# A change to a kernel

A Trainium2 kernel in raw Bass. Each change is traced through the code before it is run; then its result is given, and at the end why.

## The inputs

From the reference program:

~~~python
kernel_name = 'mk_macaron_d1_jaxref_r4_f9b17d'
~~~

The reference program's inputs, by name, type and shape:

~~~text
L0_attn_x: float32 [4, 512, 512]
L0_attn_Wq: float32 [2048, 512]
L0_attn_Wk: float32 [2048, 512]
L0_attn_Wv: float32 [2048, 512]
L0_attn_Wa: float32 [2048, 512]
L0_attn_ba: float32 [2048]
L0_attn_Wb: float32 [16, 512]
L0_attn_bb: float32 [16]
L0_attn_qconv_w: float32 [2048, 4]
L0_attn_qconv_b: float32 [2048]
L0_attn_kconv_w: float32 [2048, 4]
L0_attn_kconv_b: float32 [2048]
L0_attn_vconv_w: float32 [2048, 4]
L0_attn_vconv_b: float32 [2048]
L0_attn_Wg: float32 [2048, 512]
L0_attn_Wo: float32 [512, 2048]
L0_attn_ln_w: float32 [128]
L0_attn_ln_b: float32 [128]
L0_ffn_lut: float32 [16]
L0_ffn_gate_idx: int32 [1376, 512]
L0_ffn_up_idx: int32 [1376, 512]
L0_ffn_down_idx: int32 [512, 1376]
~~~

## The kernel

This version passes the check below. Parts that the changes do not touch are left out, as marked.

~~~python
from contextlib import ExitStack
import concourse.bass as bass
from concourse import mybir
F32 = mybir.dt.float32
BF16 = mybir.dt.bfloat16
I32 = mybir.dt.int32
ALU = mybir.AluOpType
ACT = mybir.ActivationFunctionType
AX = mybir.AxisListType
P = 128
B, T, HID = 4, 512, 512
TOK = B * T
H, D, K = 16, 128, 4
C = H * D
N = B * H
INTER, LUT = 1376, 16
KH = HID // P
OT = (INTER + P - 1) // P
OLAST = INTER - (OT - 1) * P
BLK = 512
NBLK = TOK // BLK
TT = BLK // P
EPS = 1e-5
S2 = 1.0 / D
CH = 16
SUP = 32
CPS = SUP // CH
NCH = T // CH
DH = 64
NP = N * D // DH
KW = 6 * CH
# ... lines 32 to 40 left out
class Steps:
    def __init__(self, sem, per, turn):
        self.sem, self.per, self.turn, self.n = sem, per, turn, 0
    def mark(self, ins):
        ins.then_inc(self.sem, 1)
        self.n += 1
        return self.n
    def wait(self, eng, n):
        eng.wait_ge(self.sem, self.turn * self.per + n)
    def end(self):
        assert self.n == self.per, (self.n, self.per)
class Space:
    def __init__(self, nc, ctx, tag):
        self.nc, self.ctx, self.tag = nc, ctx, tag
    def sb(self, name, shape, dt=F32):
        return self.ctx.enter_context(self.nc.sbuf_tensor(f"{self.tag}_{name}", shape, dt))
# ... lines 57 to 59 left out
    def sem(self, name):
        return self.ctx.enter_context(self.nc.semaphore(f"{self.tag}_{name}"))
    def sems(self, name, n):
        return [self.sem(f"{name}{j}") for j in range(n)]
def identity_step(pool, ident, sem):
    pool.memset(ident[:, :], 0.0).then_inc(sem, 1)
    pool.wait_ge(sem, 1)
    pool.affine_select(out=ident[:, :], in_=ident[:, :], compare_op=ALU.not_equal, fill=1.0, base=0,
                       pattern=[[-1, P]], channel_multiplier=1).then_inc(sem, 1)
def dequantise(nc, wg, wu, wd, lut, gate_idx, up_idx, down_idx, wg_d, wu_d, wd_d):
    with ExitStack() as ctx:
# ... lines 71 to 109 left out
        def _(act):
            for n, (m, src, dst) in enumerate(pieces):
# ... lines 112 to 117 left out
                act.activation(idxb[n % 2][:, 0:w], src, ACT.Copy).then_inc(cast_done, 1)
        @block.vector
        def _(dve):
            dve.wait_ge(lut_in, 16)
            for n, (m, src, dst) in enumerate(pieces):
                w = src.shape[1]
                dve.wait_ge(cast_done, n + 1)
                for k in range(LUT):
# ... lines 126 to 128 left out
                    if k == 0:
                        dve.tensor_scalar(dst, hot[0][:, 0:w], lut_sb[:, 0:1], None, ALU.mult).then_inc(acc_done, 1)
                    else:
                        dve.wait_ge(acc_done, LUT * n + k)
                        dve.scalar_tensor_tensor(dst, hot[k % 2][:, 0:w], lut_sb[:, k:k + 1], dst,
                                                 ALU.mult, ALU.add).then_inc(acc_done, 1)
def ffn(nc, tag, wg, wu, wd, src, dst, load=None):
    with ExitStack() as ctx:
        s_ = Space(nc, ctx, tag)
# ... lines 138 to 140 left out
        xnT = s_.sb("xnT", [P, KH, BLK])
        hT = s_.sb("hT", [P, OT, BLK])
        sil = [s_.sb(f"sil{j}", [P, BLK]) for j in range(2)]
        st = s_.sb("st", [P, TT, 6])
        mv = s_.sb("mv", [P, TT, 2])
        ve = s_.sb("ve", [P, TT])
        half = s_.sb("half", [P, TT])
        rstd = s_.sb("rstd", [P, TT])
        hold = s_.sb("hold", [P, 1])
        ident = s_.sb("ident", [P, P])
        tp = s_.ps("tp", 2)
        pg = s_.ps("pg", 2)
        pu = s_.ps("pu", 2)
        po = s_.ps("po", 2)
        w_in = s_.sem("w_in")
        ident_done = s_.sem("ident_done")
        half_done = s_.sem("half_done")
        x_in = s_.sems("x_in", 2)
        y_out = s_.sems("y_out", 2)
        stats = s_.sem("stats")
        rstd_done = s_.sem("rstd_done")
        xn_done = s_.sem("xn_done")
        tp_done = s_.sem("tp_done")
        tp_free = s_.sem("tp_free")
        gate_done = s_.sem("gate_done")
# ... lines 166 to 169 left out
        y_done = s_.sem("y_done")
        xv = src.rearrange("(b t p) h -> b p t h", t=TT, p=P)
        yv = dst.rearrange("(b t p) h -> b p t h", t=TT, p=P)
# ... lines 173 to 175 left out
        def _(sp):
            if load:
                for w, d in load:
                    sp.dma_start(w[:, :, :], d).then_inc(w_in, 16)
            with sp.Fori(0, NBLK // 2) as i:
                for u in range(2):
                    sp.wait_ge(y_out[u], i * 16)
                    sp.dma_start(x[u][:, :, :], xv[i * 2 + u]).then_inc(x_in[u], 16)
        @block.gpsimd
        def _(pool):
            identity_step(pool, ident, ident_done)
            pool.memset(half[:, :], -0.5).then_inc(half_done, 1)
            pool.wait_ge(half_done, 1)
            with pool.Fori(0, NBLK // 2) as i:
                for u in range(2):
                    pool.wait_ge(stats, (i * 2 + u + 1) * (2 * TT + 1))
                    pool.tensor_tensor(rstd[:, :], ve[:, :], half[:, :], ALU.pow).then_inc(rstd_done, 1)
                    pool.wait_ge(y_done, (i * 2 + u + 1) * TT)
                    pool.dma_start(yv[i * 2 + u], y[u][:, :, :]).then_inc(y_out[u], 16)
            for u in range(2):
                pool.wait_ge(y_out[u], 16 * NBLK // 2)
        @block.tensor
        def _(pe):
            pe.sem_inc(tp_free, BANKS)
            pe.sem_inc(h_done, BANKS)
            pe.wait_ge(ident_done, 2)
            if load:
                pe.wait_ge(w_in, 16 * len(load))
            with pe.Fori(0, NBLK // 2) as i:
                for u in range(2):
                    blk = i * 2 + u
                    pe.wait_ge(xn_done, (blk + 1) * TT)
                    for k in range(KH):
                        pe.wait_ge(tp_free, blk * KH + k + 1)
                        for t in range(TT):
                            last = pe.transpose(tp[k % 2][:, t * P:(t + 1) * P], xn[:, t, k * P:(k + 1) * P], ident[:, :])
                        last.then_inc(tp_done, 1)
                    pe.wait_ge(tp_free, blk * KH + KH + BANKS)
                    for o in range(OT):
# ... lines 215 to 217 left out
                        for k in range(KH):
                            last = pe.matmul(pg[bank][0:m, :], wg[:, k, o * P:o * P + m], xnT[:, k, :],
                                             start=(k == 0), stop=(k == KH - 1))
                        last.then_inc(gate_done, 1)
                        for k in range(KH):
                            last = pe.matmul(pu[bank][0:m, :], wu[:, k, o * P:o * P + m], xnT[:, k, :],
                                             start=(k == 0), stop=(k == KH - 1))
                        last.then_inc(up_done, 1)
                    pe.wait_ge(h_done, blk * OT + OT + BANKS)
                    for t in range(TT):
                        if t >= 2:
                            pe.wait_ge(y_done, blk * TT + t - 1)
                        else:
                            pe.wait_ge(y_done, blk * TT)
                        for o in range(OT):
                            m = P if o < OT - 1 else OLAST
                            last = pe.matmul(po[t % 2][:, :], hT[0:m, o, t * P:(t + 1) * P], wd[0:m, o, :],
                                             start=(o == 0), stop=(o == OT - 1))
                        last.then_inc(o_done, 1)
# ... lines 237 to 251 left out
        def _(dve):
            with dve.Fori(0, NBLK // 2) as i:
                for u in range(2):
# ... lines 255 to 268 left out
                    for t in range(TT):
                        dve.tensor_scalar(xn[:, t, :], x[u][:, t, :], mv[:, t, 0:1], rstd[:, t:t + 1],
                                          ALU.subtract, ALU.mult).then_inc(xn_done, 1)
                    for o in range(OT):
# ... lines 273 to 277 left out
                        dve.tensor_tensor(hT[0:m, o, :], sil[bank][0:m, :], pu[bank][0:m, :], ALU.mult).then_inc(h_done, 1)
                    for t in range(TT):
                        dve.wait_ge(o_done, blk * TT + t + 1)
                        dve.wait_ge(y_out[u], i * 16)
                        dve.scalar_tensor_tensor(y[u][:, t, :], po[t % 2][:, :], 0.5, x[u][:, t, :],
                                                 ALU.mult, ALU.add).then_inc(y_done, 1)
def decays(nc, x1, xnT_d, a_d, beta_d, Wa, ba, Wb, bb):
    with ExitStack() as ctx:
        s_ = Space(nc, ctx, "dc")
        x = [s_.sb(f"x{j}", [P, TT, HID]) for j in range(2)]
        xn = s_.sb("xn", [P, TT, HID])
        xnT = s_.sb("xnT", [P, KH, TOK])
        st = s_.sb("st", [P, TT, 6])
        mv = s_.sb("mv", [P, TT, 2])
        ve = s_.sb("ve", [P, TT])
        half = s_.sb("half", [P, TT])
        rstd = s_.sb("rstd", [P, TT])
        ident = s_.sb("ident", [P, P])
        wa = [s_.sb(f"wa{j}", [P, KH, BLK]) for j in range(2)]
        wb = s_.sb("wb", [P, KH, 2 * H])
        bab = s_.sb("bab", [P, C])
        bbc = s_.sb("bbc", [2 * H, 1])
        RA = 4
        sa = [s_.sb(f"sa{j}", [P, BLK]) for j in range(RA)]
        be = s_.sb("be", [2 * H, B, 2, T])
        tp = s_.ps("tp", 2)
        pa = s_.ps("pa", 4)
        ident_done = s_.sem("ident_done")
        half_done = s_.sem("half_done")
        x_in = s_.sems("x_in", 2)
        w_in = s_.sem("w_in")
        wa_in = s_.sems("wa_in", 2)
        stats = s_.sem("stats")
        rstd_done = s_.sem("rstd_done")
        xn_done = s_.sem("xn_done")
        tp_done = s_.sem("tp_done")
        tp_free = s_.sem("tp_free")
# ... lines 315 to 321 left out
        sig_done = s_.sem("sig_done")
        a_out = s_.sems("a_out", RA)
        xv = x1.rearrange("(b t p) h -> b p t h", t=TT, p=P)
        wav = Wa.rearrange("(k p) c -> p k c", p=P)
        NT = TOK // P
        CB = C // BLK
        block = ctx.enter_context(nc.Block())
        @block.sync
        def _(sp):
            sp.dma_start(x[0][:, :, :], xv[0]).then_inc(x_in[0], 16)
            sp.dma_start(x[1][:, :, :], xv[1]).then_inc(x_in[1], 16)
            sp.dma_start(wb[:, :, :], Wb.rearrange("(k p) c -> p k c", p=P)).then_inc(w_in, 16)
            sp.dma_start(bab[:, :], ba.rearrange("(o c) -> o c", o=1).broadcast_to([P, C])).then_inc(w_in, 16)
            sp.dma_start(bbc[:, :], bb.rearrange("(c o) -> c o", o=1)).then_inc(w_in, 16)
            for u in range(2):
                sp.dma_start(wa[u][:, :, :], wav[:, :, u * BLK:(u + 1) * BLK]).then_inc(wa_in[u], 16)
            for blk in range(2, NBLK):
                sp.wait_ge(xn_done, (blk - 1) * TT)
                sp.dma_start(x[blk % 2][:, :, :], xv[blk]).then_inc(x_in[blk % 2], 16)
            sp.wait_ge(tp_free, NBLK * KH + 2)
            sp.dma_start(xnT_d, xnT[:, :, :]).then_inc(xnT_out, 16)
            sp.wait_ge(nbeta_done, B)
            bv = beta_d.rearrange("(b q) c t -> q b c t", b=B)
            for b in range(B):
                sp.dma_start(bv[:, b, :, 0:T], be[:, b]).then_inc(beta_out, 16)
            for cb in range(CB):
# ... lines 348 to 351 left out
                with sp.Fori(0, NT // RA) as j:
                    for r in range(RA):
                        sp.wait_ge(sig_done, j * RA + (cb * NT + r + 1))
                        sp.dma_start(a_d[r * P:(r + 1) * P, j, cb * BLK:(cb + 1) * BLK], sa[r][:, :])\
                          .then_inc(a_out[r], 16)
            sp.wait_ge(xnT_out, 16)
            sp.wait_ge(beta_out, 16 * B)
            for r in range(RA):
                sp.wait_ge(a_out[r], 16 * CB * NT // RA)
        @block.gpsimd
        def _(pool):
            identity_step(pool, ident, ident_done)
            pool.memset(half[:, :], -0.5).then_inc(half_done, 1)
            pool.wait_ge(half_done, 1)
            for blk in range(NBLK):
                pool.wait_ge(stats, (blk + 1) * (2 * TT + 1))
                pool.tensor_tensor(rstd[:, :], ve[:, :], half[:, :], ALU.pow).then_inc(rstd_done, 1)
        @block.tensor
        def _(pe):
            pe.sem_inc(tp_free, 2)
            pe.sem_inc(sum_done, 4)
            pe.wait_ge(ident_done, 2)
            for blk in range(NBLK):
                pe.wait_ge(xn_done, (blk + 1) * TT)
                for k in range(KH):
                    pe.wait_ge(tp_free, blk * KH + k + 1)
                    for t in range(TT):
                        last = pe.transpose(tp[k % 2][:, t * P:(t + 1) * P], xn[:, t, k * P:(k + 1) * P], ident[:, :])
                    last.then_inc(tp_done, 1)
            pe.wait_ge(tp_free, NBLK * KH + 2)
            pe.wait_ge(w_in, 48)
            for b in range(B):
                if b >= 2:
                    pe.wait_ge(beta_done, b - 1)
                for k in range(KH):
                    last = pe.matmul(tp[b % 2][0:2 * H, :], wb[:, k, :], xnT[:, k, b * T:(b + 1) * T],
                                     start=(k == 0), stop=(k == KH - 1))
                last.then_inc(b_done, 1)
            with pe.Fori(0, CB // 2) as i:
                for u in range(2):
                    pe.wait_ge(wa_in[u], (i + 1) * 16)
                    for t in range(NT):
                        n = (i * 2 + u) * NT + t
                        pe.wait_ge(sum_done, n + 1)
                        for k in range(KH):
                            last = pe.matmul(pa[t % 4][:, :], xnT[:, k, t * P:(t + 1) * P], wa[u][:, k, :],
                                             start=(k == 0), stop=(k == KH - 1))
                        last.then_inc(pa_done, 1)
        @block.scalar
        def _(act):
            for blk in range(NBLK):
                for k in range(KH):
                    act.wait_ge(tp_done, blk * KH + k + 1)
                    act.activation(xnT[:, k, blk * BLK:(blk + 1) * BLK], tp[k % 2][:, :], ACT.Copy).then_inc(tp_free, 1)
            act.wait_ge(w_in, 48)
            for b in range(B):
                act.wait_ge(b_done, b + 1)
                act.activation(be[:, b, 0, :], tp[b % 2][0:2 * H, :], ACT.Sigmoid, bias=bbc[:, 0:1]).then_inc(beta_done, 1)
# ... lines 410 to 417 left out
        def _(dve):
            for blk in range(NBLK):
# ... lines 420 to 423 left out
                steps.wait(dve, n)
                for t in range(TT):
                    m = steps.mark(dve.bn_aggr(mv[:, t, :], st[:, t, :]))
                steps.wait(dve, m)
                steps.mark(dve.tensor_scalar(ve[:, :], mv[:, :, 1], EPS, None, ALU.add))
                steps.end()
                dve.wait_ge(rstd_done, blk + 1)
                if blk:
                    dve.wait_ge(tp_done, blk * KH)
                for t in range(TT):
                    dve.tensor_scalar(xn[:, t, :], x[blk % 2][:, t, :], mv[:, t, 0:1], rstd[:, t:t + 1],
                                      ALU.subtract, ALU.mult).then_inc(xn_done, 1)
            dve.wait_ge(w_in, 48)
            for cb in range(CB):
                with dve.Fori(0, NT // RA) as j:
                    for r in range(RA):
                        dve.wait_ge(pa_done, j * RA + (cb * NT + r + 1))
                        dve.wait_ge(a_out[r], (j + cb * (NT // RA)) * 16)
                        dve.tensor_tensor(sa[r][:, :], pa[r][:, :], bab[:, cb * BLK:(cb + 1) * BLK], ALU.add)\
                           .then_inc(sum_done, 1)
def heads(nc, xnT_d, kq_d, kt_d, v_d, Wqkv, conv):
    with ExitStack() as ctx:
        s_ = Space(nc, ctx, "hd")
        xnT = s_.sb("xnT", [P, KH, TOK])
# ... lines 448 to 450 left out
        ident = s_.sb("ident", [P, P])
        R = 4
        yr = [s_.sb(f"y{j}", [P, T]) for j in range(R)]
        kq = [[s_.sb(f"kq{u}{b}", [P, T, 2]) for b in range(B)] for u in range(2)]
        vr = [s_.sb(f"v{b}", [P, T]) for b in range(B)]
        tr = [s_.sb(f"t{j}", [P, TT, P]) for j in range(B)]
        kp = [s_.sb(f"kp{j}", [P, 3, TT, P], BF16) for j in range(B)]
        kr = [s_.sb(f"kr{j}", [P, TT, P]) for j in range(2)]
        pp = s_.ps("pp", R)
        pt = s_.ps("pt", 2)
        ident_done = s_.sem("ident_done")
        x_in = s_.sem("x_in")
        w_in = s_.sems("w_in", 2)
        cw_in = s_.sem("cw_in")
        cwh_done = s_.sem("cwh_done")
        proj_done = s_.sem("proj_done")
        conv_open = s_.sem("conv_open")
        taps = s_.sem("taps")
        conv_done = s_.sem("conv_done")
# ... lines 470 to 476 left out
        kq_out = [s_.sems(f"kq_out{u}", B) for u in range(2)]
        v_out = s_.sems("v_out", B)
        k_out = s_.sems("k_out", B)
# ... lines 480 to 497 left out
        def _(sp):
            for b in range(B):
                sp.dma_start(xnT[:, :, b * T:(b + 1) * T], xnT_d[:, :, b * T:(b + 1) * T]).then_inc(x_in, 16)
            with sp.Fori(0, H // 2) as i:
                for n in range(NU + LAG_EV):
                    if n < NU and UNITS[n][1] == 2:
                        u, m, b = UNITS[n]
                        sp.wait_ge(silu_done, i * NU + n + 1)
                        sp.dma_start(kq_d[:, b * H + i * 2 + u, 0:T, :], kq[u][b][:, :, :]).then_inc(kq_out[u][b], 16)
                    if n - LAG_K3 in nth and UNITS[n - LAG_K3][1] == 0:
                        u, m, b = UNITS[n - LAG_K3]
                        sp.wait_ge(k3_done, i * NKV + u * B + b + 1)
                        for part in range(3):
                            dst = kt_d[part, 0:T, b, :].rearrange("(t p) (i c) -> i p t c", p=P, c=2 * D)[i]
                            sp.dma_start(dst[:, :, u * D:(u + 1) * D], kp[b][:, part, :, :]).then_inc(k_out[b], 16)
            for b in range(B):
                for u in range(2):
                    sp.wait_ge(kq_out[u][b], 16 * (H // 2))
                sp.wait_ge(k_out[b], 48 * H)
        @block.gpsimd
        def _(pool):
            identity_step(pool, ident, ident_done)
            pool.dma_start(cw[:, :, :, :], conv.rearrange("h p m k -> p h m k")).then_inc(cw_in, 16)
            with pool.Fori(0, H // 2) as i:
                for u in range(2):
                    pool.wait_ge(proj_done, i * NU)
                    pool.dma_start(w[u][:, :, :, :], Wqkv[i * 2 + u]).then_inc(w_in[u], 16)
                for u in range(2):
                    for b in range(B):
                        pool.wait_ge(v_free, i * NKV + u * B + b + 1)
                        dst = v_d[0:T, b, :].rearrange("(t p) (h c) -> h p t c", p=P, c=D)
                        pool.dma_start(dst[i * 2 + u], tr[b][:, :, :]).then_inc(v_out[b], 16)
            for b in range(B):
                pool.wait_ge(v_out[b], 16 * H)
        @block.tensor
        def _(pe):
            pe.sem_inc(conv_done, R)
            pe.wait_ge(ident_done, 2)
            pe.wait_ge(x_in, 16 * B)
            with pe.Fori(0, H // 2) as i:
                for n in range(NU):
                    u, m, b = UNITS[n]
                    if m == 0 and b == 0:
                        pe.wait_ge(w_in[u], (i + 1) * 16)
                    pe.wait_ge(conv_done, i * NU + n + 1)
                    for k in range(KH):
                        last = pe.matmul(pp[n % R][:, :], w[u][:, m, k, :], xnT[:, k, b * T:(b + 1) * T],
                                         start=(k == 0), stop=(k == KH - 1))
                    last.then_inc(proj_done, 1)
                    if n - LAG_TR in nth:
# ... lines 548 to 550 left out
                        for t in range(TT):
                            last = pe.transpose(pt[j % 2][:, t * P:(t + 1) * P],
                                                result(n - LAG_TR)[:, t * P:(t + 1) * P], ident[:, :])
                        last.then_inc(tr_done, 1)
        @block.scalar
        def _(act):
# ... lines 557 to 565 left out
            with act.Fori(0, H // 2) as i:
                for n in range(NU):
                    u, m, b = UNITS[n]
                    if m == 0 and b == 0:
                        act.wait_ge(conv_done, i * NU + R)
                        act.activation(cwh[u][:, :, :], cw[:, bass.ds(i * 2 + u, 1), :, :].rearrange("p o m k -> p (o m) k"),
                                       ACT.Copy).then_inc(cwh_done, 1)
# ... lines 573 to 596 left out
        def _(dve):
            with dve.Fori(0, H // 2) as i:
                for n in range(NU):
# ... lines 600 to 602 left out
                    for j in range(1, K):
                        ins = dve.scalar_tensor_tensor(y[:, j:T], p[:, 0:T - j], cwh[u][:, m, K - 1 - j:K - j],
# ... lines 605 to 620 left out
def scan(nc, kq_d, kt_d, v_d, a_d, beta_d, g_d, z_d, w_d, o_d):
    with ExitStack() as ctx:
        s_ = Space(nc, ctx, "sc")
# ... lines 624 to 633 left out
        g2 = [s_.sb(f"g2{j}", [P, CH + 1, 2, CH]) for j in range(2)]
        z = s_.sb("z", [P, CH, 2, DH])
        zq = s_.sb("zq", [P, CH, DH])
        base = s_.sb("base", [P, CH, DH])
        pk = s_.sb("pk", [P, CH, DH])
        hist = s_.sb("hist", [P, CH * (CH + 1) // 2, DH])
# ... lines 640 to 653 left out
        kq_in = s_.sems("kq_in", 2)
        kt_in = s_.sem("kt_in")
        a_in = s_.sems("a_in", 2)
        g2_in = s_.sems("g2_in", 2)
        g_done = s_.sem("g_done")
        gs_done = s_.sem("gs_done")
        gs_out = s_.sems("gs_out", 2)
        z_done = s_.sem("z_done")
        zs_done = s_.sem("zs_done")
        z_out = s_.sems("z_out", 4)
        z_in = s_.sem("z_in")
        w_out = s_.sems("w_out", 3)
# ... lines 666 to 669 left out
        o_out = s_.sem("o_out")
        step = s_.sem("step")
        w_in = s_.sem("w_in")
# ... lines 673 to 676 left out
        S_dec = s_.sem("S_dec")
        S_done = s_.sem("S_done")
        LOOP = 8
        TURNS = NCH // LOOP
        GB = N * SUP // SBLK
# ... lines 682 to 691 stand in the diff
        ov_d = o_d.rearrange("t b (q d) -> (b q) t d", d=DH)
        block = ctx.enter_context(nc.Block())
        def load_chunk(sp, u, t0):
            sp.dma_start(av[u][:, :, :], av_d[:, bass.ds(t0, CH), :]).then_inc(a_in[u], 16)
            sp.dma_start(vv[u][:, :, :], vv_d[:, bass.ds(t0, CH), :]).then_inc(a_in[u], 16)
            sp.dma_start(bt[u][:, :, :], beta_d[:, :, bass.ds(t0, CH)]).then_inc(a_in[u], 16)
        def load_kt(sp, t0):
            for r, parts in STACK:
                for part in range(parts):
                    lo = r + part * CH
                    sp.dma_start(kt[lo:lo + CH, :, :].rearrange("s n d -> s (n d)"),
                                 kt_d[part, bass.ds(t0, CH)].rearrange("t b c -> t (b c)")).then_inc(kt_in, 16)
        def load_g(sp, u, par, j):
            for half in range(2):
                for q in range(2):
                    src = gdv[par, j * CH:(j + 1) * CH, q, :, j * CH:(j + 1) * CH].rearrange("t n s -> n t s")
                    dst = g2[u][half:P:2, q:q + CH, 1 - q, :]
                    sp.dma_start(dst, src).then_inc(g2_in[u], 16)
        @block.sync
        def _(sp):
            sp.dma_start(kq[0][:, :, :, :], kq_d[:, :, 0:SUP, :]).then_inc(kq_in[0], 16)
            load_chunk(sp, 0, 0)
            sp.dma_start(kq_d[:, :, T:T + SUP, :], kq_d[:, :, 0:SUP, :]).then_inc(pad_done, 16)
            for d in (a_d, v_d):
                sp.dma_start(d[T:T + CH], d[0:CH]).then_inc(pad_done, 16)
            sp.dma_start(beta_d[:, :, T:T + CH], beta_d[:, :, 0:CH]).then_inc(pad_done, 16)
# ... lines 718 to 725 left out
            with sp.Fori(0, TURNS) as i:
                for cc in range(LOOP):
# ... lines 728 to 745 left out
                    if j == CPS - 1:
# ... lines 747 to 752 left out
                        for m in range(2):
                            sp.wait_ge(gs_out[m], (i * SPT + cc // CPS + 2) * (16 * GB // 2))
                        load_g(sp, nu, (cc // CPS + 1) % 2, 0)
                    for part in range(3):
                        if part < 2:
                            sp.wait_ge(wp_done, c * 2 + (part + 1))
                        else:
                            sp.wait_ge(step, c * STEP + (W_END + 2))
                        sp.dma_start(w_d[part * CH:(part + 1) * CH, :].rearrange("s (p d) -> p s d", d=DH),
                                     wp[:, part, :, :]).then_inc(w_out[part], 16)
                    for part, (r, copies) in enumerate(STACK):
                        sp.wait_ge(w_out[part], c * 16 + 16)
                        for lo in range(r, r + copies * CH, CH):
                            sp.dma_start(wt[lo:lo + CH, :, :].rearrange("s n d -> s (n d)"),
                                         w_d[part * CH:(part + 1) * CH, :]).then_inc(w_in, 16)
# ... lines 768 to 773 left out
        def _(act):
            def g_banks(sup):
                for m in range(GB):
                    act.wait_ge(g_done, sup * GB + m + 1)
                    act.wait_ge(gs_out[m % 2], sup * (16 * GB // 2) + 16 * (m // 2))
                    act.activation(gs[m % 2][:, :], pG[m % 2][0:2 * SUP, :], ACT.Copy).then_inc(gs_done, 1)
            g_banks(0)
            with act.Fori(0, TURNS) as i:
                for cc in range(LOOP):
                    c = i * LOOP + cc
                    if cc % CPS == CPS - 1:
# ... lines 785 to 795 stand in the diff
                    act.wait_ge(step, c * STEP + W_END)
                    act.wait_ge(w_out[0], c * 16)
                    act.activation(wp[:, 0, :, :], w_at(CH - 1), ACT.Copy).then_inc(wp_done, 1)
                    act.wait_ge(step, c * STEP + (W_END + 1))
                    act.wait_ge(w_out[1], c * 16)
                    act.activation(wp[:, 1, :, :], pk[:, :, :], ACT.Copy).then_inc(wp_done, 1)
                    q_terms(CH - 2)
                    q_terms(CH - 1)
                    for m in range(NSB):
# ... lines 805 to 808 left out
                        act.activation(za[32 * q:32 * q + 32, mm * NPB:(mm + 1) * NPB, :].rearrange("p n d -> p (n d)"),
                                       pz[m % 2][0:32, :], ACT.Copy).then_inc(zs_done, 1)
# ... lines 811 to 815 left out
        def _(pe):
            def g_banks(sup, par):
                for m in range(GB):
# ... lines 819 to 822 left out
                    for n in range(GN):
                        x = kq[par][:, m * GN + n, :, :]
                        last = pe.matmul(pG[m % 2][0:2 * SUP, n * SUP:(n + 1) * SUP], x.rearrange("p t a -> p (t a)"), x[:, :, 0],
                                         start=True, stop=True)
                    last.then_inc(g_done, 1)
# ... lines 828 to 831 left out
            with pe.Fori(0, TURNS) as i:
                for cc in range(LOOP):
# ... lines 834 to 849 left out
                    def update(m):
                        if m >= 2:
                            pe.wait_ge(S_done, c * NSB + m - 1)
                        for n in range(NPB):
                            nn = m * NPB + n
                            last = pe.matmul(pU[m % 2][:, n * D:(n + 1) * D], kt[0:KW, nn, :], wt[0:KW, nn, :],
                                             start=True, stop=True)
                        last.then_inc(U_done, 1)
                    def project(m):
                        pe.wait_ge(S_done, c * NSB + m + 1)
                        if m >= 2:
                            pe.wait_ge(zs_done, (c + 1) * NSB + m - 1)
                        else:
                            pe.wait_ge(zs_done, (c + 1) * NSB)
                        for n in range(NPB):
                            nn = m * NPB + n
                            last = pe.matmul(pz[m % 2][0:32, n * D:(n + 1) * D],
                                             kq[par1][:, nn, j1 * CH:(j1 + 1) * CH, :].rearrange("p t a -> p (t a)"), S[:, nn, :],
                                             start=True, stop=True)
                        last.then_inc(z_done, 1)
# ... lines 870 to 929 left out
        def _(dve):
            dve.wait_ge(start, 5)
            with dve.Fori(0, TURNS) as i:
                for cc in range(LOOP):
# ... lines 934 to 938 left out
                    n = st.mark(dve.tensor_tensor(pk[:, :, :], z[:, :, 0, :], nbA[:, :, :], ALU.mult))
                    st.wait(dve, n)
                    n = st.mark(dve.tensor_tensor(base[:, :, :], pk[:, :, :], vv[u][:, :, :], ALU.add))
                    dve.wait_ge(g2_in[u], (i * 4 + cc // 2 + 1) * 64)
                    for t in range(CH):
                        w = w_at(t)
                        if t:
                            st.wait(dve, n)
                            st.mark(dve.tensor_tensor(w[:, 0:t, :], w_at(t - 1), mid(av[u][:, t, :], 1, t), ALU.mult))
                            st.wait(dve, red)
                            n = st.mark(dve.scalar_tensor_tensor(w[:, t, :], rk[:, :], bt[u][:, 1, t:t + 1], base[:, t, :],
                                                                 ALU.mult, ALU.add))
                        st.wait(dve, n)
                        if t < CH - 1:
                            dst = pk[:, 0:t + 1, :] if t else rk[:, :].unsqueeze(1)
                            red = st.mark(dve.tensor_tensor(dst, w, mid(g2[u][:, t + 1, 1, 0:t + 1], 2, DH), ALU.mult))
                            if t:
                                st.wait(dve, red)
                                red = st.mark(dve.tensor_reduce(rk[:, :], pk[:, 0:t + 1, :].rearrange("p s d -> p d s"),
                                                                AX.X, ALU.add))
                    assert st.n == W_END
                    def bank(m):
                        return S[:, m * NPB:(m + 1) * NPB, :].rearrange("p n d -> p (n d)")
                    def decay(banks):
                        for m in banks:
                            dve.wait_ge(A_done, c * NSB + m + 1)
                            dve.tensor_tensor(bank(m), bank(m), pA[m % 2][:, :], ALU.mult).then_inc(S_dec, 1)
                    decay(range(0, 2))
                    dve.wait_ge(wp_done, c * 2 + 1)
                    st.mark(dve.tensor_tensor(pk[:, :, :], w_at(CH - 1), wp[:, 0, :, :], ALU.subtract))
                    decay(range(2, 4))
                    dve.wait_ge(wp_done, c * 2 + 2)
                    dve.wait_ge(w_out[2], c * 16)
                    st.mark(dve.tensor_tensor(wp[:, 2, :, :], pk[:, :, :], wp[:, 1, :, :], ALU.subtract))
# ... lines 973 to 987 stand in the diff
    with ExitStack() as ctx:
        s_ = Space(nc, ctx, "ao")
        wg = s_.sb("wg", [P, KH, C])
# ... lines 991 to 997 stand in the diff
        st = s_.sb("st", [P, H, 6])
        mv = s_.sb("mv", [P, H, 2])
        ve = s_.sb("ve", [P, H])
        half = s_.sb("half", [P, H])
# ... lines 1002 to 1015 stand in the diff
        rstd_done = s_.sem("rstd_done")
        on_done = s_.sem("on_done")
        g_done = s_.sem("g_done")
        t_done = s_.sem("t_done")
        sig_done = s_.sem("sig_done")
        aff_done = s_.sem("aff_done")
        gated = s_.sem("gated")
        p_done = s_.sem("p_done")
        y_done = s_.sem("y_done")
        y_out = s_.sem("y_out")
        ov = o_d.rearrange("(t p) b c -> b p t c", p=P)
        xv = x1.rearrange("(b t p) h -> b p t h", t=TT, p=P)
        yv = x2.rearrange("(b t p) h -> b p t h", t=TT, p=P)
        STATS = 2 * H + 1
# ... lines 1030 to 1048 stand in the diff
            pool.memset(half[:, :], -0.5).then_inc(half_done, 1)
            pool.wait_ge(half_done, 1)
            with pool.Fori(0, B) as b:
                for t in range(TT):
                    pool.wait_ge(stats, (b * TT + t + 1) * STATS)
                    pool.tensor_tensor(rstd[:, :], ve[:, :], half[:, :], ALU.pow).then_inc(rstd_done, 1)
                pool.wait_ge(y_done, b * TT + TT)
                pool.dma_start(yv[b], x[:, :, :]).then_inc(y_out, 16)
# ... lines 1057 to 1131 stand in the diff
        return nc.dram_tensor(name, tuple(shape), dt, kind="Internal").ap()
    ffn_d = [scratch(n + "_d", s) for n, s in ffn_w]
    x1, x2 = scratch("x1_d", [TOK, HID]), scratch("x2_d", [TOK, HID])
    xnT_d = scratch("xnT_d", [P, KH, TOK])
    a_d, v_d = (scratch(n, [T + CH, B, C]) for n in ("a_d", "v_d"))
    kt_d = scratch("kt_d", [3, T, B, C], BF16)
    o_d = scratch("o_d", [T, B, C])
    beta_d = scratch("beta_d", [NP, 2, T + CH])
    kq_d = scratch("kq_d", [P, N, T + SUP, 2])
    z_d = scratch("z_d", [4, 2 * CH, N * D // 4])
    w_d = scratch("w_d", [3 * CH, N * D], BF16)
# ... lines 1143 to 1146 left out
    def first(wg, wu, wd):
        dequantise(nc, wg, wu, wd, t["lut"], t["gate_idx"], t["up_idx"], t["down_idx"], *ffn_d)
        ffn(nc, "f1", wg, wu, wd, t["x"], x1)
    def second(wg, wu, wd):
        ffn(nc, "f2", wg, wu, wd, x2, t["out"], load=list(zip((wg, wu, wd), ffn_d)))
    with_weights("m1", first)
    decays(nc, x1, xnT_d, a_d, beta_d, t["Wa"], t["ba"], t["Wb"], t["bb"])
    heads(nc, xnT_d, kq_d, kt_d, v_d, t["Wqkv"], t["conv"])
    scan(nc, kq_d, kt_d, v_d, a_d, beta_d, g_d, z_d, w_d, o_d)
    attn_out(nc, x1, xnT_d, o_d, x2, t["Wg"], t["Wo"], t["ln_w"], t["ln_b"])
    with_weights("m2", second)
def kernel(**inputs):
# ... lines 1159 to 1162 left out
    per_head = lambda W: W.reshape(H, D, KH, P).transpose(0, 3, 2, 1)
# ... lines 1164 to 1181 left out
~~~

## The check

Each version is built for the chip and then run in the instruction-level simulator with its race detector on. The run must end, and the outputs must be finite and agree with the reference within bounds. A version can fail by a data race, a semaphore race, a deadlock, NaN or inf, wrong values, a read of memory that it has not written, or a refusal by the build. The simulator fills memory that was never written with NaN and refuses most reads of bytes that still belong to an earlier tile.

## Change 1, to the kernel above

~~~diff
--- before.py
+++ after.py
@@ -682,10 +682,12 @@
         GN = SBLK // SUP
         PREP = CH + 7
         W_END = 3 + 4 * (CH - 2) + 2
-        STEP = W_END + 2 + CH - 1
+        STEP = W_END + 2 + CH
         SPT = LOOP // CPS
+        def terms(t):
+            return hist[:, t * (t + 1) // 2:(t + 1) * (t + 2) // 2, :]
         def w_at(t):
-            return hist[:, t * (t + 1) // 2:(t + 1) * (t + 2) // 2, :] if t else base[:, 0:1, :]
+            return terms(t) if t else base[:, 0:1, :]
         gdv = g_d
         av_d = a_d.rearrange("t b (q d) -> (b q) t d", d=DH)
         vv_d = v_d.rearrange("t b (q d) -> (b q) t d", d=DH)
@@ -785,11 +787,9 @@
                         g_banks(i * SPT + cc // CPS + 1)
                     def q_terms(t):
                         for x in range(t + 1):
-                            dst = w_at(t)[:, x, :] if t else o[:, 0, :]
-                            ins = act.activation(dst, w_at(t)[:, x, :], ACT.Copy, scale=g2[cc % 2][:, t + 1, 0, x:x + 1])
+                            ins = act.activation(terms(t)[:, x, :], w_at(t)[:, x, :], ACT.Copy, scale=g2[cc % 2][:, t + 1, 0, x:x + 1])
                         ins.then_inc(pq_done, 1)
                     act.wait_ge(g2_in[cc % 2], (i * 4 + cc // 2 + 1) * 64)
-                    act.wait_ge(o_out, c * 16)
                     for t in range(CH - 2):
                         act.wait_ge(step, c * STEP + 4 * t + 4)
                         q_terms(t)
@@ -973,15 +973,16 @@
                     decay(range(4, NSB))
                     def q_sum(t):
                         dve.wait_ge(pq_done, c * CH + t + 1)
-                        st.mark(dve.tensor_reduce(o[:, t, :], w_at(t).rearrange("p s d -> p d s"), AX.X, ALU.add))
-                    BETWEEN = 12
+                        st.mark(dve.tensor_reduce(o[:, t, :], terms(t).rearrange("p s d -> p d s"), AX.X, ALU.add))
+                    BETWEEN = 13
+                    dve.wait_ge(o_out, c * 16)
                     for m in range(NSB):
                         dve.wait_ge(U_done, c * NSB + m + 1)
                         dve.wait_ge(S_dec, c * NSB + m + 1)
                         dve.tensor_tensor(bank(m), bank(m), pU[m % 2][:, :], ALU.add).then_inc(S_done, 1)
                         if m < BETWEEN:
-                            q_sum(m + 1)
-                    for t in range(BETWEEN + 1, CH):
+                            q_sum(m)
+                    for t in range(BETWEEN, CH):
                         q_sum(t)
                     st.end()
 def attn_out(nc, x1, xnT_d, o_d, x2, Wg, Wo, ln_w, ln_b):
@@ -991,7 +992,7 @@
         wo = s_.sb("wo", [P, H, HID])
         lnw = s_.sb("lnw", [P, 1])
         lnb = s_.sb("lnb", [P, 1])
-        o = [s_.sb(f"o{j}", [P, TT, C]) for j in range(2)]
+        o = s_.sb("o", [P, TT, C])
         oT = s_.sb("oT", [P, H, T])
         xnT = s_.sb("xnT", [P, KH, T])
         x = s_.sb("x", [P, TT, HID])
@@ -1002,14 +1003,16 @@
         rstd = s_.sb("rstd", [P, H])
         hold = s_.sb("hold", [P, 1])
         ident = s_.sb("ident", [P, P])
-        gg = [s_.sb(f"g{j}", [P, T]) for j in range(2)]
+        gg = s_.sb("g", [P, H, T])
         pg = s_.ps("pg", 2)
         pt = s_.ps("pt", 2)
         po = s_.ps("po", 2)
         ident_done = s_.sem("ident_done")
         half_done = s_.sem("half_done")
-        w_in = s_.sem("w_in")
-        o_in = s_.sems("o_in", 2)
+        ln_in = s_.sem("ln_in")
+        wg_in = s_.sem("wg_in")
+        wo_in = s_.sem("wo_in")
+        o_in = s_.sem("o_in")
         xT_in = s_.sem("xT_in")
         x_in = s_.sem("x_in")
         stats = s_.sem("stats")
@@ -1030,19 +1033,25 @@
         block = ctx.enter_context(nc.Block())
         @block.sync
         def _(sp):
-            sp.dma_start(lnw[:, :], ln_w.rearrange("(c o) -> c o", o=1)).then_inc(w_in, 16)
-            sp.dma_start(lnb[:, :], ln_b.rearrange("(c o) -> c o", o=1)).then_inc(w_in, 16)
-            sp.dma_start(wg[:, :, :], Wg.rearrange("(k p) c -> p k c", p=P)).then_inc(w_in, 16)
-            sp.dma_start(wo[:, :, :], Wo.rearrange("(k p) c -> p k c", p=P)).then_inc(w_in, 16)
-            with sp.Fori(0, B // 2) as i:
-                for u in range(2):
-                    b = i * 2 + u
-                    sp.wait_ge(t_done, i * (2 * H))
-                    sp.dma_start(o[u][:, :, :], ov[b]).then_inc(o_in[u], 16)
-                    sp.wait_ge(g_done, b * H)
-                    sp.dma_start(xnT[:, :, :], xnT_d[:, :, bass.ds(b * T, T)]).then_inc(xT_in, 16)
-                    sp.wait_ge(y_out, b * 16)
-                    sp.dma_start(x[:, :, :], xv[b]).then_inc(x_in, 16)
+            sp.dma_start(o[:, 0, :], o_d[0:P, 0, :]).then_inc(o_in, 16)
+            sp.dma_start(xnT[:, :, :], xnT_d[:, :, 0:T]).then_inc(xT_in, 16)
+            wgv = Wg.rearrange("(k p) c -> p k c", p=P)
+            for q in range(TT):
+                sp.dma_start(wg[:, :, q * C // TT:(q + 1) * C // TT], wgv[:, :, q * C // TT:(q + 1) * C // TT])\
+                  .then_inc(wg_in, 16)
+                if q:
+                    sp.dma_start(o[:, q, :], o_d[q * P:(q + 1) * P, 0, :]).then_inc(o_in, 16)
+            sp.dma_start(lnw[:, :], ln_w.rearrange("(c o) -> c o", o=1)).then_inc(ln_in, 16)
+            sp.dma_start(lnb[:, :], ln_b.rearrange("(c o) -> c o", o=1)).then_inc(ln_in, 16)
+            sp.dma_start(x[:, :, :], xv[0]).then_inc(x_in, 16)
+            sp.dma_start(wo[:, :, :], Wo.rearrange("(k p) c -> p k c", p=P)).then_inc(wo_in, 16)
+            with sp.Fori(1, B) as b:
+                sp.wait_ge(g_done, b * H)
+                sp.dma_start(xnT[:, :, :], xnT_d[:, :, bass.ds(b * T, T)]).then_inc(xT_in, 16)
+                sp.wait_ge(t_done, b * H)
+                sp.dma_start(o[:, :, :], ov[b]).then_inc(o_in, 16 * TT)
+                sp.wait_ge(y_out, b * 16)
+                sp.dma_start(x[:, :, :], xv[b]).then_inc(x_in, 16)
         @block.gpsimd
         def _(pool):
             identity_step(pool, ident, ident_done)
@@ -1057,75 +1066,94 @@
             pool.wait_ge(y_out, 16 * B)
         @block.tensor
         def _(pe):
-            pe.sem_inc(gated, 2)
+            def gates(b, waits):
+                for h in range(H):
+                    if waits and h % TT == 0:
+                        pe.wait_ge(wg_in, 16 * (h // TT + 1))
+                    pe.wait_ge(sig_done, b * H + h + 1)
+                    for k in range(KH):
+                        last = pe.matmul(pg[h % 2][:, :], wg[:, k, h * D:(h + 1) * D], xnT[:, k, :],
+                                         start=(k == 0), stop=(k == KH - 1))
+                    last.then_inc(g_done, 1)
+            def project(b):
+                pe.wait_ge(on_done, (b * TT + TT) * H)
+                for h in range(H):
+                    pe.wait_ge(aff_done, b * H + h + 1)
+                    for t in range(TT):
+                        last = pe.transpose(pt[h % 2][:, t * P:(t + 1) * P], o[:, t, h * D:(h + 1) * D], ident[:, :])
+                    last.then_inc(t_done, 1)
+                pe.wait_ge(gated, b * H + H)
+                for t in range(TT):
+                    if t >= 2:
+                        pe.wait_ge(y_done, b * TT + t - 1)
+                    else:
+                        pe.wait_ge(y_done, b * TT)
+                    for h in range(H):
+                        last = pe.matmul(po[t % 2][:, :], oT[:, h, t * P:(t + 1) * P], wo[:, h, :],
+                                         start=(h == 0), stop=(h == H - 1))
+                    last.then_inc(p_done, 1)
+            pe.sem_inc(sig_done, 2)
+            pe.sem_inc(aff_done, 2)
             pe.wait_ge(ident_done, 2)
-            pe.wait_ge(w_in, 64)
-            with pe.Fori(0, B // 2) as i:
-                for u in range(2):
-                    b = i * 2 + u
-                    pe.wait_ge(xT_in, b * 16 + 16)
-                    pe.wait_ge(on_done, (b * TT + TT) * H)
-                    for h in range(H):
-                        pe.wait_ge(gated, b * H + h + 1)
-                        for k in range(KH):
-                            last = pe.matmul(pg[h % 2][:, :], wg[:, k, h * D:(h + 1) * D], xnT[:, k, :],
-                                             start=(k == 0), stop=(k == KH - 1))
-                        last.then_inc(g_done, 1)
-                        for t in range(TT):
-                            last = pe.transpose(pt[h % 2][:, t * P:(t + 1) * P], o[u][:, t, h * D:(h + 1) * D], ident[:, :])
-                        last.then_inc(t_done, 1)
-                    pe.wait_ge(gated, b * H + H + 2)
-                    for t in range(TT):
-                        if t >= 2:
-                            pe.wait_ge(y_done, b * TT + t - 1)
-                        else:
-                            pe.wait_ge(y_done, b * TT)
-                        for h in range(H):
-                            last = pe.matmul(po[t % 2][:, :], oT[:, h, t * P:(t + 1) * P], wo[:, h, :],
-                                             start=(h == 0), stop=(h == H - 1))
-                        last.then_inc(p_done, 1)
+            pe.wait_ge(xT_in, 16)
+            gates(0, True)
+            pe.wait_ge(wo_in, 16)
+            with pe.Fori(0, B - 1) as b:
+                project(b)
+                pe.wait_ge(xT_in, b * 16 + 32)
+                gates(b + 1, False)
+            project(B - 1)
         @block.scalar
         def _(act):
-            act.wait_ge(w_in, 64)
+            act.wait_ge(ln_in, 32)
             with act.Fori(0, B) as b:
                 for h in range(H):
                     act.wait_ge(g_done, b * H + h + 1)
-                    act.wait_ge(gated, b * H + h + 1)
-                    act.activation(gg[h % 2][:, :], pg[h % 2][:, :], ACT.Sigmoid).then_inc(sig_done, 1)
+                    act.wait_ge(gated, b * H)
+                    act.activation(gg[:, h, :], pg[h % 2][:, :], ACT.Sigmoid).then_inc(sig_done, 1)
+                for h in range(H):
                     act.wait_ge(t_done, b * H + h + 1)
                     act.wait_ge(p_done, b * TT)
                     act.activation(oT[:, h, :], pt[h % 2][:, :], ACT.Identity, bias=lnb[:, 0:1], scale=lnw[:, 0:1])\
                        .then_inc(aff_done, 1)
         @block.vector
         def _(dve):
-            with dve.Fori(0, B // 2) as i:
-                for u in range(2):
-                    b = i * 2 + u
-                    dve.wait_ge(o_in[u], i * 16 + 16)
-                    for t in range(TT):
-                        s = Steps(stats, STATS, b * TT + t)
-                        for h in range(H):
-                            n = s.mark(dve.bn_stats(st[:, h, :], o[u][:, t, h * D:(h + 1) * D]))
-                        s.wait(dve, n)
-                        dve.memset(hold[:, :], 0.0)
-                        for h in range(H):
-                            n = s.mark(dve.bn_aggr(mv[:, h, :], st[:, h, :]))
-                        s.wait(dve, n)
-                        s.mark(dve.tensor_scalar(ve[:, :], mv[:, :, 1], EPS / S2, None, ALU.add))
-                        s.end()
-                        dve.wait_ge(rstd_done, b * TT + t + 1)
-                        for h in range(H):
-                            blk = o[u][:, t, h * D:(h + 1) * D]
-                            dve.tensor_scalar(blk, blk, mv[:, h, 0:1], rstd[:, h:h + 1], ALU.subtract, ALU.mult)\
-                               .then_inc(on_done, 1)
-                    for h in range(H):
-                        dve.wait_ge(sig_done, b * H + h + 1)
-                        dve.wait_ge(aff_done, b * H + h + 1)
-                        dve.tensor_tensor(oT[:, h, :], oT[:, h, :], gg[h % 2][:, :], ALU.mult).then_inc(gated, 1)
-                    dve.wait_ge(x_in, b * 16 + 16)
-                    for t in range(TT):
-                        dve.wait_ge(p_done, b * TT + t + 1)
-                        dve.tensor_tensor(x[:, t, :], x[:, t, :], po[t % 2][:, :], ALU.add).then_inc(y_done, 1)
+            def normalise(b, t):
+                s = Steps(stats, STATS, b * TT + t)
+                for h in range(H):
+                    n = s.mark(dve.bn_stats(st[:, h, :], o[:, t, h * D:(h + 1) * D]))
+                s.wait(dve, n)
+                dve.memset(hold[:, :], 0.0)
+                for h in range(H):
+                    n = s.mark(dve.bn_aggr(mv[:, h, :], st[:, h, :]))
+                s.wait(dve, n)
+                s.mark(dve.tensor_scalar(ve[:, :], mv[:, :, 1], EPS / S2, None, ALU.add))
+                s.end()
+                dve.wait_ge(rstd_done, b * TT + t + 1)
+                for h in range(H):
+                    blk = o[:, t, h * D:(h + 1) * D]
+                    dve.tensor_scalar(blk, blk, mv[:, h, 0:1], rstd[:, h:h + 1], ALU.subtract, ALU.mult)\
+                       .then_inc(on_done, 1)
+            def gate(b):
+                for h in range(H):
+                    dve.wait_ge(aff_done, b * H + h + 3)
+                    dve.tensor_tensor(oT[:, h, :], oT[:, h, :], gg[:, h, :], ALU.mult).then_inc(gated, 1)
+                dve.wait_ge(x_in, b * 16 + 16)
+            def residual(b, t):
+                dve.wait_ge(p_done, b * TT + t + 1)
+                dve.tensor_tensor(x[:, t, :], x[:, t, :], po[t % 2][:, :], ALU.add).then_inc(y_done, 1)
+            for t in range(TT):
+                dve.wait_ge(o_in, 16 * (t + 1))
+                normalise(0, t)
+            with dve.Fori(0, B - 1) as b:
+                gate(b)
+                dve.wait_ge(o_in, b * (16 * TT) + 2 * 16 * TT)
+                for t in range(TT):
+                    normalise(b + 1, t)
+                    residual(b, t)
+            gate(B - 1)
+            for t in range(TT):
+                residual(B - 1, t)
 def program(nc, t):
     ffn_w = [("wg", [P, KH, INTER]), ("wu", [P, KH, INTER]), ("wd", [P, OT, HID])]
     def scratch(name, shape, dt=F32):
~~~

### Trace

**Step 1. Hunks in order.**
- Scan: `STEP` grows by one. `terms(t)` names a slice of `hist`, and `w_at(0)` stays on `base`.
- Scan, scalar: `q_terms(0)` writes `hist` row 0 instead of `o[:, 0, :]`. The `o_out` wait leaves this engine.
- Scan, vector: the `o_out` wait arrives, `q_sum` runs from t=0, and `BETWEEN` becomes 13.
- attn_out memory: `o` becomes one buffer and `gg` becomes `[P, H, T]`.
- attn_out semaphores: `w_in` splits into `ln_in`, `wg_in` and `wo_in`. `o_in` becomes a single semaphore.
- attn_out sync: split first loads, then `Fori(1, B)`.
- attn_out tensor: `gates` and `project`, with seeds on `sig_done` and `aff_done` and none on `gated`.
- attn_out scalar: all sigmoids, then all affines.
- attn_out vector: `normalise(b + 1, t)` now precedes `residual(b, t)`.
- attn_out gpsimd: its loop is not changed.

**Step 2. Are the scan marks right?** Two marks precede the t loop, t=0 gives 1, t=1..14 give 4 each, and t=15 gives 2. The total is 61 = `W_END`. Two subtractions follow, then 16 `q_sum` calls, making 79 = 61 + 2 + 16. The passing count was 78 with 15 calls. For the split, the line defining `NSB` is left out, but `N * D` is 8192 and a bank holds 512 fp32, so it should be 16 banks. Then m=0..12 gives `q_sum(0..12)` and the tail gives 13..15. `st.end()` is met.

**Step 3. Is `hist` row 0 written before it is read, and free when rewritten?** `terms(0)` is `hist[:, 0:1, :]`, while `w_at(1)` starts at row 1. The scalar engine writes row 0 and then raises `pq_done`; `q_sum(0)` waits for `c * CH + 1`. In the next chunk the writer waits for `step` at `c * STEP + 4`, which lies beyond every mark of the previous chunk, including the old `q_sum(0)`. Row 0 is ordered both ways.

**Step 4. Is `o` in the scan safe without the scalar wait?** The vector engine is now its only writer in the printed lines, and `dve.wait_ge(o_out, c * 16)` stands before the first `q_sum`. The old wait stood earlier in the chunk, so moving it later adds no cycle. The store of `o` is in left-out lines. `base` row 0 is read by `q_terms(0)` before `pq_done`, which the vector engine awaits before the next chunk.

**Step 5. Space in attn_out.** `wg`, `wo`, `o`, `oT` and `gg` take 32 KiB each, and `xnT` and `x` take 8 KiB each, for 176 KiB plus small tiles. The old form had 64 KiB for `o` and 4 KiB for `gg`, so the total shrinks by 4 KiB. It fits in about 208 KiB.

**Step 6. Are the PSUM handoffs right?** For `pg`, `gates` waits `sig_done >= b*H+h+1`. With 2 seeded, that means sigmoid h-2 is done. At h=2 the value 3 needs sigmoid 0, the last reader of `pg[0]`. `pt` uses `aff_done` in the same way. For `po`, t=2 waits `y_done >= b*TT+1`, which is `residual(b, 0)`. All three pairs are ordered.

**Step 7. Does the multiply by `gg` have its data?** It waits `aff_done >= b*H+h+3`, which is the two seeds plus h+1 affines. The sigmoids precede the affines on the scalar queue, which the Trainium skill's PSUM page calls strict FIFO. Rewriting `gg` waits `gated >= b*H`, all multiplies of earlier batches. An affine needs `t_done`, which comes after the tensor engine's seeds, so the seeds cannot be late.

**Step 8. Are the split first loads distinguished?** The four `o[:, q, :]` loads share `o_in` with no wait between them, and `normalise(0, t)` waits `16 * (t + 1)`. The four `wg` pieces share `wg_in`, waited at 16, 32, 48 and 64. The Trainium skill's DMA page says that two DMAs in flight on one semaphore can fill each other's count, because each participating engine posts its own increment. The wait for 16 therefore does not prove that piece 0 landed. This is a possible semaphore race, dependent on completion order or on how the detector treats the queue.

**Step 9. Can the new vector order progress against gpsimd?** The unchanged gpsimd loop, for b=0, waits `stats` at 1..4 times `STATS` and makes `rstd_done` reach 4. Next comes `pool.wait_ge(y_done, b * TT + TT)`, that is `y_done >= 4`. Only afterwards does it store and begin b=1, where the fifth `rstd` is computed.

The vector engine runs `normalise(0, 0..3)`, consuming `rstd_done` 1..4. It enters `Fori(0, B - 1)` with b=0 and does `gate(0)`: the affines arrive from `project(0)`, and `x_in` 16 comes from the first load. It then waits `o_in >= 128`. The first four loads give 64. Sync in turn b=1 sees `g_done` 16 and `t_done` 16, then loads with an increment of 64. The value is reached.

Then `normalise(1, 0)` marks its statistics and executes `dve.wait_ge(rstd_done, b * TT + t + 1)` with b=1, t=0, so it needs 5. `residual(0, 0)` stands after this call, so `y_done` is still 0.

**Step 10. Does anything else break that circle?** `rstd_done` is raised only by the gpsimd `tensor_tensor` with `ALU.pow`. `y_done` is raised only in `residual`, on the vector engine. Nothing seeds either: the tensor engine's `sem_inc` lines name `sig_done` and `aff_done`. So gpsimd needs `y_done` 4 from four residuals placed behind `normalise(1, 0)`, and `normalise(1, 0)` needs the fifth `rstd`, placed behind that wait. The old order ran all four residuals of a batch before the next batch's statistics, so it had no circle. The tensor engine also stops at t=2 in `project(0)`, on `y_done >= 1`.

**Step 11. Other loops.** The `xnT` reload waits `g_done >= b*H`, and `gates(b + 1)` waits `xT_in >= b*16+32`; for b=0 that is the second load. The `x` reload waits `y_out >= b*16`. These match.

**Step 12. Weighing.** The scan part closes. Two places in attn_out stay open: the shared DMA semaphores, a fault only if another piece's increments meet a wait, and the cycle between the vector engine and gpsimd, which holds on every schedule. The semaphore race stands earlier in time and might be reported first, but the certain fault ranks higher. The forecast is a hang in attn_out, with the vector engine on `rstd_done` 5 and gpsimd on `y_done` 4.

Verdict before the run: it deadlocks (chance of passing: 3 in 100).

### Result

The version failed with a semaphore race.

~~~text
SemaphoreRace: DVE (I-14576) waits for semaphore $225 ao_o_in >= 16, which can be met by SP (I-13781) (incremented it to 16) and also by SP (I-13789) (incremented it to 64): on hardware the wait may pass after either.
~~~

## Trying a fix

Step 8 found it: `normalise(0, 0)` waits `o_in` for 16, and the increments of I-13781 and of I-13789, which took it to 64, share that semaphore. `wg_in` has the same slip. One semaphore per piece cures both. Steps 9 and 10 name the deadlock behind it, mended too.

~~~diff
--- before.py
+++ after.py
@@ -1011,7 +1011,7 @@
         half_done = s_.sem("half_done")
         ln_in = s_.sem("ln_in")
-        wg_in = s_.sem("wg_in")
+        wg_in = s_.sems("wg_in", TT)
         wo_in = s_.sem("wo_in")
-        o_in = s_.sem("o_in")
+        o_in = s_.sems("o_in", TT)
         xT_in = s_.sem("xT_in")
         x_in = s_.sem("x_in")
@@ -1034,12 +1034,12 @@
         @block.sync
         def _(sp):
-            sp.dma_start(o[:, 0, :], o_d[0:P, 0, :]).then_inc(o_in, 16)
+            sp.dma_start(o[:, 0, :], o_d[0:P, 0, :]).then_inc(o_in[0], 16)
             sp.dma_start(xnT[:, :, :], xnT_d[:, :, 0:T]).then_inc(xT_in, 16)
             wgv = Wg.rearrange("(k p) c -> p k c", p=P)
             for q in range(TT):
                 sp.dma_start(wg[:, :, q * C // TT:(q + 1) * C // TT], wgv[:, :, q * C // TT:(q + 1) * C // TT])\
-                  .then_inc(wg_in, 16)
+                  .then_inc(wg_in[q], 16)
                 if q:
-                    sp.dma_start(o[:, q, :], o_d[q * P:(q + 1) * P, 0, :]).then_inc(o_in, 16)
+                    sp.dma_start(o[:, q, :], o_d[q * P:(q + 1) * P, 0, :]).then_inc(o_in[q], 16)
             sp.dma_start(lnw[:, :], ln_w.rearrange("(c o) -> c o", o=1)).then_inc(ln_in, 16)
             sp.dma_start(lnb[:, :], ln_b.rearrange("(c o) -> c o", o=1)).then_inc(ln_in, 16)
@@ -1050,5 +1050,5 @@
                 sp.dma_start(xnT[:, :, :], xnT_d[:, :, bass.ds(b * T, T)]).then_inc(xT_in, 16)
                 sp.wait_ge(t_done, b * H)
-                sp.dma_start(o[:, :, :], ov[b]).then_inc(o_in, 16 * TT)
+                sp.dma_start(o[:, :, :], ov[b]).then_inc(o_in[0], 16)
                 sp.wait_ge(y_out, b * 16)
                 sp.dma_start(x[:, :, :], xv[b]).then_inc(x_in, 16)
@@ -1058,10 +1058,15 @@
             pool.memset(half[:, :], -0.5).then_inc(half_done, 1)
             pool.wait_ge(half_done, 1)
-            with pool.Fori(0, B) as b:
+            for t in range(TT):
+                pool.wait_ge(stats, (t + 1) * STATS)
+                pool.tensor_tensor(rstd[:, :], ve[:, :], half[:, :], ALU.pow).then_inc(rstd_done, 1)
+            with pool.Fori(0, B - 1) as b:
                 for t in range(TT):
-                    pool.wait_ge(stats, (b * TT + t + 1) * STATS)
+                    pool.wait_ge(stats, (b * TT + TT + t + 1) * STATS)
                     pool.tensor_tensor(rstd[:, :], ve[:, :], half[:, :], ALU.pow).then_inc(rstd_done, 1)
                 pool.wait_ge(y_done, b * TT + TT)
                 pool.dma_start(yv[b], x[:, :, :]).then_inc(y_out, 16)
+            pool.wait_ge(y_done, B * TT)
+            pool.dma_start(yv[B - 1], x[:, :, :]).then_inc(y_out, 16)
             pool.wait_ge(y_out, 16 * B)
         @block.tensor
@@ -1070,5 +1075,5 @@
                 for h in range(H):
                     if waits and h % TT == 0:
-                        pe.wait_ge(wg_in, 16 * (h // TT + 1))
+                        pe.wait_ge(wg_in[h // TT], 16)
                     pe.wait_ge(sig_done, b * H + h + 1)
                     for k in range(KH):
@@ -1144,9 +1149,9 @@
                 dve.tensor_tensor(x[:, t, :], x[:, t, :], po[t % 2][:, :], ALU.add).then_inc(y_done, 1)
             for t in range(TT):
-                dve.wait_ge(o_in, 16 * (t + 1))
+                dve.wait_ge(o_in[t], 16)
                 normalise(0, t)
             with dve.Fori(0, B - 1) as b:
                 gate(b)
-                dve.wait_ge(o_in, b * (16 * TT) + 2 * 16 * TT)
+                dve.wait_ge(o_in[0], b * 16 + 32)
                 for t in range(TT):
                     normalise(b + 1, t)
~~~

Each first piece now has its own semaphore. Later `o` loads add 16 to `o_in[0]`, only after `t_done`, so behind the earlier wait. On gpsimd the `rstd` of batch b+1 comes before the store of batch b, as the vector order needs, which opens the circle. Six more semaphores bring the stage to 25 in the printed lines, likely within the pool. Remaining risk is a fault past attn_out, or a count in the new gpsimd loop; a pass is likely. Chance of passing: 88 in 100.

The patched version stopped with an error in the simulator.

~~~text
RuntimeError: Attempt to update semaphore #108 f2_tp_free but uncleared and last updated by dq_stored
~~~

### A second try, on top of the first

The semaphore race is gone and no hang was reported, but the first patch fell short on semaphore supply. The message names `f2_tp_free` on #108, still holding a value left by `dq_stored`: a later stage was given an uncleared, used semaphore. In the changed version `ao_o_in`, sixth in attn_out, was $225; `y_out` is then likely 238 and `f2_tp_free`, twelfth in `ffn`, 250. Six more make 256, past the last of 256 numbers, 0 to 255. The original attn_out took 18 semaphores, change 1 took 19, the first patch 25. A repair must return to 18. Single `o_in` and `wg_in` suffice if sync waits for each piece before issuing the next. The ln loads share `wo_in`, waited at their total of 48.

~~~diff
--- before.py
+++ after.py
@@ -1010,8 +1010,7 @@
         ident_done = s_.sem("ident_done")
         half_done = s_.sem("half_done")
-        ln_in = s_.sem("ln_in")
-        wg_in = s_.sems("wg_in", TT)
+        wg_in = s_.sem("wg_in")
         wo_in = s_.sem("wo_in")
-        o_in = s_.sems("o_in", TT)
+        o_in = s_.sem("o_in")
         xT_in = s_.sem("xT_in")
         x_in = s_.sem("x_in")
@@ -1034,14 +1033,17 @@
         @block.sync
         def _(sp):
-            sp.dma_start(o[:, 0, :], o_d[0:P, 0, :]).then_inc(o_in[0], 16)
+            sp.dma_start(o[:, 0, :], o_d[0:P, 0, :]).then_inc(o_in, 16)
             sp.dma_start(xnT[:, :, :], xnT_d[:, :, 0:T]).then_inc(xT_in, 16)
             wgv = Wg.rearrange("(k p) c -> p k c", p=P)
             for q in range(TT):
+                if q:
+                    sp.wait_ge(wg_in, 16 * q)
                 sp.dma_start(wg[:, :, q * C // TT:(q + 1) * C // TT], wgv[:, :, q * C // TT:(q + 1) * C // TT])\
-                  .then_inc(wg_in[q], 16)
+                  .then_inc(wg_in, 16)
                 if q:
-                    sp.dma_start(o[:, q, :], o_d[q * P:(q + 1) * P, 0, :]).then_inc(o_in[q], 16)
-            sp.dma_start(lnw[:, :], ln_w.rearrange("(c o) -> c o", o=1)).then_inc(ln_in, 16)
-            sp.dma_start(lnb[:, :], ln_b.rearrange("(c o) -> c o", o=1)).then_inc(ln_in, 16)
+                    sp.wait_ge(o_in, 16 * q)
+                    sp.dma_start(o[:, q, :], o_d[q * P:(q + 1) * P, 0, :]).then_inc(o_in, 16)
+            sp.dma_start(lnw[:, :], ln_w.rearrange("(c o) -> c o", o=1)).then_inc(wo_in, 16)
+            sp.dma_start(lnb[:, :], ln_b.rearrange("(c o) -> c o", o=1)).then_inc(wo_in, 16)
             sp.dma_start(x[:, :, :], xv[0]).then_inc(x_in, 16)
             sp.dma_start(wo[:, :, :], Wo.rearrange("(k p) c -> p k c", p=P)).then_inc(wo_in, 16)
@@ -1050,5 +1052,5 @@
                 sp.dma_start(xnT[:, :, :], xnT_d[:, :, bass.ds(b * T, T)]).then_inc(xT_in, 16)
                 sp.wait_ge(t_done, b * H)
-                sp.dma_start(o[:, :, :], ov[b]).then_inc(o_in[0], 16)
+                sp.dma_start(o[:, :, :], ov[b]).then_inc(o_in, 16)
                 sp.wait_ge(y_out, b * 16)
                 sp.dma_start(x[:, :, :], xv[b]).then_inc(x_in, 16)
@@ -1075,5 +1077,5 @@
                 for h in range(H):
                     if waits and h % TT == 0:
-                        pe.wait_ge(wg_in[h // TT], 16)
+                        pe.wait_ge(wg_in, 16 * (h // TT + 1))
                     pe.wait_ge(sig_done, b * H + h + 1)
                     for k in range(KH):
@@ -1103,5 +1105,5 @@
             pe.wait_ge(xT_in, 16)
             gates(0, True)
-            pe.wait_ge(wo_in, 16)
+            pe.wait_ge(wo_in, 48)
             with pe.Fori(0, B - 1) as b:
                 project(b)
@@ -1111,5 +1113,4 @@
         @block.scalar
         def _(act):
-            act.wait_ge(ln_in, 32)
             with act.Fori(0, B) as b:
                 for h in range(H):
@@ -1117,4 +1118,5 @@
                     act.wait_ge(gated, b * H)
                     act.activation(gg[:, h, :], pg[h % 2][:, :], ACT.Sigmoid).then_inc(sig_done, 1)
+                act.wait_ge(wo_in, 48)
                 for h in range(H):
                     act.wait_ge(t_done, b * H + h + 1)
@@ -1149,9 +1151,9 @@
                 dve.tensor_tensor(x[:, t, :], x[:, t, :], po[t % 2][:, :], ALU.add).then_inc(y_done, 1)
             for t in range(TT):
-                dve.wait_ge(o_in[t], 16)
+                dve.wait_ge(o_in, 16 * (t + 1))
                 normalise(0, t)
             with dve.Fori(0, B - 1) as b:
                 gate(b)
-                dve.wait_ge(o_in[0], b * 16 + 32)
+                dve.wait_ge(o_in, b * 16 + (16 * TT + 16))
                 for t in range(TT):
                     normalise(b + 1, t)
~~~

The stage again takes 18 semaphores, as in the passing kernel, so the second `ffn` should get the same numbers as before. Each later increment of `o_in` or `wg_in` is ordered after a sync wait for the earlier ones, so no wait can be met by the wrong piece. The new sync waits depend only on loads already issued and add no circle. The gpsimd order stays. What remains is a fault in the second `ffn`, which change 1 leaves alone. Chance of passing: 92 in 100.

The patched version passed the check.

The pass bears out both cures: each piece waits for the one before on sync, and gpsimd now computes the next batch's `rstd` before the store. No run tested either alone, and the patched version was not run on a chip. The first pieces no longer overlap within `wg` or `o`. "likely within the pool" was false, as the second run showed. The number 250 is inferred, partly past left-out lines. So is the need to return to 18: the pass shows only that 18 is enough. The sentence on each later increment holds for the first pieces; the `o` loads of later batches are ordered by `sp.wait_ge(t_done, b * H)`, not by a sync wait on `o_in`.

## Why change 1 failed

An uncounted increment is safe if ordered after the wait, or after the increments that the wait counted. Four loads in flight were neither for a partial count. The starting kernel gave each `o[u]` its own semaphore and took `w_in` at its total of 64.

A chip could give wrong values: `bn_stats` could read bytes of `o` that have not landed, and the Trainium skill's DMA page reports such stale reads on trn2.

The second run shows another rule: a stage may not update, under a new name, a semaphore number on which an earlier stage left a value that nothing cleared. The core has 256, so each added one can push a later stage onto a used number.

The trace in hindsight. Step 8 found the right lines but left them as "a possible semaphore race, dependent on completion order or on how the detector treats the queue", and step 12 called it "a fault only if another piece's increments meet a wait" and ranked it below the hang. The detector reports a wait that can be met by one of several unordered increments and also by another, so no unlucky order is needed. The printed code gave a hint: where its lines show both the loads and the wait, the starting kernel waits for loads in flight together at the group's total, as in `pe.wait_ge(x_in, 16 * B)` and `pe.wait_ge(w_in, 48)`.

Steps 9 and 10 hold on recount, though the hang itself was never run: both patches had already reordered gpsimd. The counts of 61 and 79 marks and the 176 KiB also stand.

Step 5 counted space but no step counted semaphores. Change 1 took attn_out from 18 to 19, which likely already pushes the last semaphore of the second `ffn` onto a used number; that rests on left-out lines 166 to 169. The patched version is back at 18.

To carry over. When several DMA loads share a semaphore, check for each wait whether an increment that it does not count is ordered neither after the wait nor after the increments that it counts. The detector can report such a wait before a hang that lies later in the run. Before adding semaphores as the cure, count them across all stages.
